# A change to a kernel

A Trainium2 kernel in raw Bass. Each change is traced through the code before it is run; then its result is given, and at the end why.

## The inputs

From the reference program:

~~~python
kernel_name = 'mk_vit_tower_cls_d1_tok_img512_r4_7e84dc'
~~~

The reference program's inputs, by name, type and shape:

~~~text
x: float32 [16, 96, 96, 3]
cls_tok: float32 [1, 1, 128]
L0_tok_conv_w: float32 [16, 16, 15, 128]
L0_tok_conv_b: float32 [128]
L0_tok_gamma: float32 [128]
L0_tok_beta: float32 [128]
L0_tok_dense_w: float32 [128, 128]
L0_tok_dense_b: float32 [128]
L0_attn_Wqkv: float32 [384, 128]
L0_attn_gamma: float32 [384]
L0_attn_beta: float32 [384]
L0_attn_Wproj: float32 [128, 128]
L0_attn_bproj: float32 [128]
L0_ffn_router_w: float32 [128, 8]
L0_ffn_w1: float32 [8, 128, 512]
L0_ffn_b1: float32 [8, 512]
L0_ffn_w2: float32 [8, 512, 128]
L0_ffn_b2: float32 [8, 128]
L0_ffn_gamma: float32 [8, 128]
L0_ffn_beta: float32 [8, 128]
~~~

## The kernel

This version passes the check below. Parts that the changes do not touch are left out, as marked.

~~~python
from contextlib import ExitStack
import numpy as np
import concourse.bass as bass
from concourse import mybir
F32 = mybir.dt.float32
BF16 = mybir.dt.bfloat16
F32R = mybir.dt.float32r
ALU = mybir.AluOpType
ACT = mybir.ActivationFunctionType
AX = mybir.AxisListType
B, IMG, CH, PATCH, D = 16, 96, 3, 16, 128
SIDE = IMG // PATCH
NP = SIDE * SIDE
NT = NP + 1
TOK = B * NT
PTOK = B * NP
TILES = -(-TOK // 128)
PAD = TILES * 128
HEADS, HD = 8, 16
E, F = 8, 512
FT = F // 128
BANK = 512
CUTS = ((0, BANK), (BANK, TOK))
PCUTS = ((0, BANK), (BANK, PTOK))
XROW = (IMG + 2) * CH
RNE = float(2 ** 23)
TIE = float(2 ** -22)
CAP = 4.0
V_B1, V_B2, V_CONVB, V_TG, V_TB, V_DENSEB, V_AG, V_AB, V_BPROJ, V_CLS, NV = 0, 32, 40, 41, 42, 43, 44, 47, 50, 51, 52
C_ID, C_CENTRE, C_NOT_LAST, C_NOT_FIRST, C_EVEN, C_ODD, C_RANK, C_TOP, C_BOTTOM, C_EPS, C_KEEP, CN = \
    0, 128, 256, 257, 258, 259, 260, 268, 269, 270, 273, 275
EPS = (1e-3, 1e-5, 1e-6)
# ... lines 33 to 49 left out
    def __init__(self, eng, sem):
        self.eng, self.sem, self.n = eng, sem, 0
    def mark(self, ins):
        self.n += 1
        ins.then_inc(self.sem, 1)
    def wait(self):
        self.eng.wait_ge(self.sem, self.n)
    def then(self, ins):
        self.mark(ins)
        self.wait()
def vit_layer(nc, consts, x, cls_tok, conv_w, conv_b, tok_g, tok_b, dense_w, dense_b, wqkv, attn_g, attn_b,
              wproj, bproj, router_w, w1, b1, w2, b2, ffn_g, ffn_b, out):
    with ExitStack() as ctx:
        def sb(name, shape, dt=F32):
            return ctx.enter_context(nc.sbuf_tensor(name, shape, dt))
        def sem(name):
            return ctx.enter_context(nc.semaphore(name))
        cst = sb("cst", [128, CN])
# ... lines 68 to 74 left out
        vecT = sb("vecT", [128, NV])
        vecC = sb("vecC", [128, NV])
        dw = sb("dw", [128, D])
        dwg = sb("dwg", [128, 2, D])
        c0 = sb("c0", [128, 2])
# ... lines 80 to 88 left out
        h0 = sb("h0", [128, 2, PTOK])
        h1 = sb("h1", [128, PTOK])
        H = sb("H", [128, B, NT])
        Hc = sb("Hc", [128, B, NT])
        wt = sb("wt", [128, 4, D])
        wtT = sb("wtT", [128, 5, D])
        wrem = sb("wrem", [128, 2, 5, D])
        wpart = sb("wpart", [128, 3, 5, D], BF16)
# ... lines 97 to 105 left out
        A = sb("A", [128, 4, B // 2, 2 * NT], BF16)
# ... lines 107 to 110 left out
        L = sb("L", [128, TILES, E])
# ... lines 112 to 118 left out
        junk = sb("junk", [128, TILES, 128], BF16)
# ... lines 120 to 126 left out
        with ExitStack() as scope:
            def room(name, shape, dt=F32):
                return scope.enter_context(nc.sbuf_tensor(name, shape, dt))
# ... lines 130 to 132 left out
            XT = room("XT", [128, 8, PTOK])
# ... lines 134 to 138 left out
        raw = sb("raw", [128, 2, E // 2, F])
        parts = sb("parts", [128, E, 4, F], F32R)
        slot_w = sb("slot_w", [128, 2, 4, F], F32R)
        cen = sb("cen", [128, 2, F])
        w2m = sb("w2m", [128, E, FT])
        w2s = sb("w2s", [128, E, FT])
        rel = sb("rel", [128, 2, TOK])
        with ExitStack() as scope:
            pre = scope.enter_context(nc.sbuf_tensor("pre", [128, 3, TOK], F32))
            pre2 = scope.enter_context(nc.sbuf_tensor("pre2", [128, 3, TOK], F32))
            spk = scope.enter_context(nc.sbuf_tensor("spk", [128, TOK], F32))
            spk2 = scope.enter_context(nc.sbuf_tensor("spk2", [128, TOK], F32))
            av0 = scope.enter_context(nc.sbuf_tensor("av0", [128, 4, 4, NT], F32))
            av = scope.enter_context(nc.sbuf_tensor("av", [128, B, NT], F32))
        hs = sb("hs", [128, 2, FT, TOK], F32R)
        X3p = sb("X3p", [128, 2, TOK], F32R)
        PS = ctx.enter_context(nc.psum_tensor("PS", [128, 8, BANK], F32))
        def wide(bank, cols):
            return PS[:, bank:bank + 2, :].rearrange("p b n -> p (b n)")[:, 0:cols]
        def halves(bank):
            return PS[:, bank:bank + 2, 0:TOK // 2]
        def in_halves(row):
            return row.rearrange("p (h n) -> p h n", h=2)
        def tile5(bank, t, rows=128):
            return PS[0:rows, bank + t // 4, (t % 4) * 128:(t % 4) * 128 + 128]
        s_cst, s_x, s_vec = sem("s_cst"), [sem("s_x0"), sem("s_x1")], sem("s_vec")
        s_halo_rows = sem("s_halo_rows")
        s_w = [[sem(f"s_shift{i}_half{m}") for i in range(5)] for m in range(2)]
        s_whalo, s_wt, s_dw, s_rw, s_w1, s_w2, s_gb = (sem(n) for n in
                                                      ("s_whalo", "s_wt", "s_dw", "s_rw", "s_w1", "s_w2", "s_gb"))
# ... lines 169 to 174 left out
        small_ps, small_sb = sem("small_ps"), sem("small_sb")
        wk_ok, conv_ps, y_ok, sq_ok = sem("wk_ok"), sem("conv_ps"), sem("y_ok"), sem("sq_ok")
        dense_ok = sem("dense_ok")
        var_ps, v_ok, root_ok, diag_ok, bc_ps = sem("var_ps"), sem("v_ok"), sem("root_ok"), sem("diag_ok"), sem("bc_ps")
        t_ps, t_sb = sem("t_ps"), sem("t_sb")
        h0_ok, h_ok = sem("h0_ok"), sem("h_ok")
        wcen_ok, wpart_ok, wrem_ok, xs_ok = sem("wcen_ok"), sem("wpart_ok"), sem("wrem_ok"), sem("xs_ok")
        w1_high, w1_low, w2_cen, w2_high, w2_low = (sem(n) for n in ("w1_high", "w1_low", "w2_cen", "w2_high", "w2_low"))
        x3p_ok, hi_ok, lo_dve, lo_pool, zg_ok = (sem(n) for n in ("x3p_ok", "hi_ok", "lo_dve", "lo_pool", "zg_ok"))
# ... lines 184 to 190 left out
        w2m_ok, out_ok, z_last = sem("w2m_ok"), sem("out_ok"), sem("z_last")
        w1_slot, w2_slot, b1_slot = ([sem(f"{n}_slot{i}") for i in range(2)] for n in ("w1", "w2", "b1"))
        g_ps, relu_ok, mm2_done, ysum_ok, turn_ps, ssq_ok, froot, z_ok, acc_ok, fch, ffac = (sem(n) for n in (
            "g_ps", "relu_ok", "mm2_done", "ysum_ok", "turn_ps", "ssq_ok", "froot", "z_ok", "acc_ok", "fch", "ffac"))
        beta_ps, beta_sb, s_out = sem("beta_ps"), sem("beta_sb"), sem("s_out")
        dve_own, pool_own, act_own = sem("dve_own"), sem("pool_own"), sem("act_own")
        def gather(copy, k):
            m, c = k // 3, k % 3
            pix = xin[:, 1 + 8 * m:9 + 8 * m, CH:CH + IMG * CH].rearrange("p r (j w c) -> p j r w c", w=PATCH, c=CH)
            return copy(own_px[:, k, :, :].rearrange("p j (r w) -> p j r w", w=PATCH), pix[:, :, :, :, c])
        block = ctx.enter_context(nc.Block())
        @block.sync
        def _(sp):
# ... lines 204 to 236 left out
            for half in range(2):
# ... lines 238 to 240 left out
                else:
                    sp.wait_ge(xt_ps, 8)
                four = slice(half * E // 2, (half + 1) * E // 2)
                nc.sync.dma_start(raw[:, 1, :, :].rearrange("p e (f d) -> p e f d", d=D),
                                  w2[four].rearrange("e (f p) d -> p e f d", p=128)).then_inc(s_w2, 16)
                nc.sync.dma_start(raw[:, 0, :, :], w1[four].rearrange("e p f -> p e f")).then_inc(s_w1, 16)
            def fill(e, slot):
                one = e if isinstance(e, int) else bass.ds(e, 1)
                src = parts[:, e, :, :] if isinstance(e, int) else parts[:, bass.ds(e, 1), :, :].rearrange("p o k f -> p (o k) f")
                nc.sync.dma_start(slot_w[:, slot, 0:2, :].bitcast(F32), src[:, 0:2, :].bitcast(F32)).then_inc(w1_slot[slot], 16)
                nc.sync.dma_start(slot_w[:, slot, 2:4, :].bitcast(F32), src[:, 2:4, :].bitcast(F32)).then_inc(w2_slot[slot], 16)
                nc.sync.dma_start(b1s[:, slot, :], vecT[:, bass.ds(e * FT + V_B1, FT)]).then_inc(b1_slot[slot], 16)
            for e in range(2):
                sp.wait_ge(w1_low, e + 1)
                sp.wait_ge(w1_high, e + 1)
                sp.wait_ge(w2_low, e + 1)
                sp.wait_ge(w2_high, e + 1)
                fill(e, e)
            sp.wait_ge(w1_low, E)
            sp.wait_ge(w1_high, E)
            sp.wait_ge(w2_low, E)
            sp.wait_ge(w2_high, E)
            with sp.Fori(0, E // 2 - 1) as i:
                for slot in range(2):
                    sp.wait_ge(mm2_done, i * (2 * FT) + (slot + 1) * FT)
                    fill(i * 2 + (slot + 2), slot)
            rows = out.rearrange("b n d -> (b n) d")
            for t in range(TILES):
                sp.wait_ge(out_ok, t + 1)
                n = min(128, TOK - 128 * t)
                nc.sync.dma_start(rows[128 * t:128 * t + n, :], acc[0:n, t, :]).then_inc(s_out, 16)
            sp.wait_ge(s_out, 16 * TILES)
        @block.gpsimd
        def _(pool):
# ... lines 275 to 288 left out
            for side, row, mask in ((2, 0, C_TOP), (3, PATCH + 1, C_BOTTOM)):
                for c in range(CH):
                    nc.gpsimd.tensor_scalar(
                        halo[:, :, c, side, :],
                        xw[:, row, 1:IMG + 1, c].rearrange("p (j w) -> p j w", w=PATCH),
                        cst[0:96, mask:mask + 1], None, ALU.mult).then_inc(halo_ok, 1)
            pool.wait_ge(small_sb, 3)
            pool.wait_ge(tails, 8)
            nc.gpsimd.tensor_scalar(H[:, :, 0], sq[:, 0:B], 0.0, vecT[:, V_CLS:V_CLS + 1], ALU.mult, ALU.add).then_inc(h_ok, 1)
            nc.gpsimd.tensor_scalar(Hc[:, :, 0], sq[:, 0:B], 0.0, vecC[:, V_CLS:V_CLS + 1], ALU.mult, ALU.add).then_inc(h_ok, 1)
            left = wtT[:, :, :]
            for part in range(2):
                pool.wait_ge(wpart_ok, part + 1)
                nc.gpsimd.tensor_tensor(wrem[:, part, :, :], left, wpart[:, part, :, :], ALU.subtract).then_inc(wrem_ok, 1)
                left = wrem[:, part, :, :]
            for e in range(E):
                at = e % (E // 2)
                if at == 0:
                    pool.wait_ge(s_w2, 16 * (e // 4 + 1))
                    pool.wait_ge(s_w1, 16 * (e // 4 + 1))
                pool.wait_ge(w2m_ok, e + 1)
                if e >= 2:
                    pool.wait_ge(w2_high, e - 1)
                nc.gpsimd.tensor_tensor(cen[:, e % 2, :].rearrange("p (f d) -> p f d", d=D),
                                        raw[:, 1, at, :].rearrange("p (f d) -> p f d", d=D),
                                        w2m[:, e, :].unsqueeze(2).to_broadcast([128, FT, D]), ALU.subtract).then_inc(w2_cen, 1)
                pool.wait_ge(w1_high, e + 1)
                nc.gpsimd.tensor_tensor(parts[:, e, 1, :], raw[:, 0, at, :], parts[:, e, 0, :].bitcast(F32),
                                        ALU.subtract).then_inc(w1_low, 1)
                pool.wait_ge(w2_high, e + 1)
                nc.gpsimd.tensor_tensor(parts[:, e, 3, :], cen[:, e % 2, :], parts[:, e, 2, :].bitcast(F32),
                                        ALU.subtract).then_inc(w2_low, 1)
            def low(e, f, begin=False):
                pool.wait_ge(hi_ok, e * FT + (f + 1))
                if not begin:
                    pool.wait_ge(mm2_done, e * FT + (f + 1 - FT))
                nc.gpsimd.tensor_tensor(hs[:, 1, f, :], rel[:, f % 2, :], hs[:, 0, f, :].bitcast(F32),
                                        ALU.subtract).then_inc(lo_pool, 1)
            def add(e):
                pool.wait_ge(z_ok, e + 2)
                gamma = gbc[:, e:e + 1, :] if isinstance(e, int) else gbc[:, bass.ds(e, 1), :]
                nc.gpsimd.tensor_tensor(zg[:, :, :], z[:, :, :], gamma.to_broadcast([128, TILES, D]), ALU.mult).then_inc(zg_ok, 1)
                pool.wait_ge(zg_ok, e + 1)
                pool.wait_ge(acc_ok, e + 1)
                nc.gpsimd.tensor_tensor(acc[:, :, :], acc[:, :, :], zg[:, :, :], ALU.add).then_inc(acc_ok, 1)
            def window(e, begin=False, end=False):
                low(e, 3, begin)
                if not begin:
                    add(e - 1)
                if not end:
                    low(e + 1, 1)
            low(0, 1, begin=True)
            pool.wait_ge(s_gb, 32)
            window(0, begin=True)
            with pool.Fori(0, E // 2 - 1) as i:
# ... lines 344 to 347 left out
        def _(pe):
# ... lines 349 to 390 left out
            def squares(n, bank):
                pe.wait_ge(sq_ok, n)
                for t in range(TILES):
                    mm = nc.tensor.matmul(PS[:, bank, t:t + 1], sq[:, 128 * t:128 * t + 128], ones[:, :], start=True, stop=True)
                mm.then_inc(var_ps, 1)
            def spread(n, bank):
                for t in range(TILES):
                    pe.wait_ge(diag_ok, TILES * (n - 1) + t + 1)
                    mm = nc.tensor.matmul(tile5(bank, t), twos[:, :], diag[:, t, :], start=True, stop=True)
                mm.then_inc(bc_ps, 1)
            pe.wait_ge(y_ok, 1)
            pe.wait_ge(dense_ok, 2)
            for v in range(2):
                for n, (a, b) in enumerate(PCUTS):
                    mm = nc.tensor.matmul(PS[:, 2 * v + n, 0:b - a], dwg[:, v, :], ysb[:, a:b], start=True, stop=True)
                mm.then_inc(t_ps, 1)
            pe.wait_ge(small_sb, 4)
            nc.tensor.matmul(PS[:, 4, 202:203], centre, c0[:, 0:1], start=True, stop=True).then_inc(small_ps, 1)
            squares(1, 6)
            pe.wait_ge(small_sb, 5)
            spread(1, 4)
            squares(2, 6)
            spread(2, 4)
            pe.wait_ge(wpart_ok, 3)
            pe.wait_ge(xs_ok, 1)
            for which, bank in ((1, 0), (0, 2), (2, 6)):
# ... lines 417 to 421 left out
            def scores(rnd, banks):
                for p in range(4):
                    pr = 4 * rnd + p
                    for half in range(2):
                        col = NT * (2 * pr + half)
                        for hp in range(4):
                            mm = nc.tensor.matmul(
                                PS[64 * half:64 * half + 64, banks[hp], 2 * NT * p:2 * NT * p + 2 * NT],
                                kvs[32 * hp:32 * hp + 32, 0, col:col + 64], qe[32 * hp:32 * hp + 32, :, col:col + NT],
                                start=True, stop=True)
                mm.then_inc(sc_ps, 1)
# ... lines 433 to 477 left out
            def exact(bank, w, x, start, stop):
                for k, (i, j) in enumerate(((0, 0), (0, 1), (1, 0))):
                    for n in range(2):
                        mm = nc.tensor.matmul(PS[:, bank + n, 0:TOK // 2], w[i], x[j][:, n * TOK // 2:(n + 1) * TOK // 2],
                                              start=start and k == 0, stop=stop and k == 2)
                return mm
            def first(slot, f):
                exact(2 * (f % 2), [slot_w[:, slot, k, 128 * f:128 * f + 128] for k in (0, 1)],
                      [X3p[:, k, :] for k in (0, 1)], True, True).then_inc(g_ps, 1)
            def second(slot, f):
                exact(4, [slot_w[:, slot, k, 128 * f:128 * f + 128] for k in (2, 3)],
                      [hs[:, k, f, :] for k in (0, 1)], f == 0, f == FT - 1).then_inc(mm2_done, 1)
            def turn_back():
                for t in range(TILES):
                    mm = nc.tensor.transpose(tile5(6, t), ysum[:, 128 * t:128 * t + 128], ident)
                mm.then_inc(turn_ps, 1)
            def window(pair, slot, begin=False, end=False):
                e = pair * 2 + slot
                for f in range(FT):
                    pe.wait_ge(relu_ok, e * FT + (f + 1))
                    if f < 2:
                        first(slot, f + 2)
                    elif not end:
                        if f == 2:
                            pe.wait_ge(w1_slot[1 - slot], pair * 16 + 16 * (1 + slot))
                        first(1 - slot, f - 2)
                    if f == 0:
                        pe.wait_ge(w2_slot[slot], pair * 16 + 16)
                        if not begin:
                            pe.wait_ge(ysum_ok, e)
                    pe.wait_ge(hi_ok, e * FT + (f + 1))
                    if f % 2:
                        pe.wait_ge(lo_pool, e * 2 + (f // 2 + 1))
                    else:
                        pe.wait_ge(lo_dve, e * 2 + (f // 2 + 1))
                    second(slot, f)
                    if f == 0 and not begin:
                        pe.wait_ge(ysum_ok, e)
                        pe.wait_ge(z_ok, e)
                        turn_back()
            pe.wait_ge(w1_slot[0], 16)
            pe.wait_ge(x3p_ok, 2)
            first(0, 0)
            first(0, 1)
            window(0, 0, begin=True)
            with pe.Fori(0, E // 2 - 1) as i:
                window(i, 1)
                window(i + 1, 0)
# ... lines 526 to 539 left out
        def _(act):
            def own_pixels(m):
                act.wait_ge(s_x[m], 16)
                for c in (0, 1):
                    gather(nc.scalar.copy, 3 * m + c).then_inc(px_act, 1)
            def evacuate(k):
                rows = 128 if k < 7 else 64
                act.wait_ge(xt_ps, k + 1)
                at = 2 * (k % 2)
                nc.scalar.copy(
                    XT[0:rows, k, :].rearrange("p (q b j) -> p b j q", j=3, b=2),
                    PS[0:rows, at:at + 2, 0:288].rearrange("p b (j q) -> p b j q", j=3)).then_inc(xt_sb, 1)
            own_pixels(0)
            evacuate(0)
            evacuate(1)
            own_pixels(1)
            for k in range(2, 8):
                evacuate(k)
            act.wait_ge(small_ps, 1)
            nc.scalar.copy(wtT[:, 0:4, :], PS[:, 5, :].rearrange("p (k c) -> p k c", k=4)).then_inc(small_sb, 1)
            act.wait_ge(small_ps, 2)
            nc.scalar.copy(vecT[:, :], PS[:, 4, 0:NV]).then_inc(small_sb, 1)
            act.wait_ge(small_ps, 3)
            nc.scalar.copy(vecC[:, :], PS[:, 4, 128:128 + NV]).then_inc(small_sb, 1)
            act.wait_ge(wcen_ok, 1)
            nc.scalar.copy(wpart[:, 0, :, :], wtT[:, :, :]).then_inc(wpart_ok, 1)
            for part in (1, 2):
                act.wait_ge(wrem_ok, part)
                nc.scalar.copy(wpart[:, part, :, :], wrem[:, part - 1, :, :]).then_inc(wpart_ok, 1)
            def high(e):
                at = e % (E // 2)
                act.wait_ge(s_w1, 16 * (e // 4 + 1))
                act.wait_ge(conv_ps, 1)
                nc.scalar.copy(parts[:, e, 0, :], raw[:, 0, at, :]).then_inc(w1_high, 1)
                act.wait_ge(w2_cen, e + 1)
                nc.scalar.copy(parts[:, e, 2, :], cen[:, e % 2, :]).then_inc(w2_high, 1)
            act.wait_ge(conv_ps, 1)
            nc.scalar.activation(ysb[:, :], wide(6, PTOK), ACT.Identity, bias=vecC[:, V_CONVB:V_CONVB + 1]).then_inc(y_ok, 1)
            act.wait_ge(tails, 8)
            act.wait_ge(h_ok, 2)
            nc.scalar.activation(sq[:, 0:PTOK], wide(6, PTOK), ACT.Square, bias=vecC[:, V_CONVB:V_CONVB + 1]).then_inc(sq_ok, 1)
            def root(n):
                act.wait_ge(v_ok, n)
                nc.scalar.activation(r_s[:, :], r_v[:, :], ACT.Sqrt).then_inc(root_ok, 1)
            act.wait_ge(small_ps, 4)
            nc.scalar.activation(c0[:, 0:1], PS[:, 4, 200:201], ACT.Identity,
                                 bias=vecT[:, V_DENSEB:V_DENSEB + 1]).then_inc(small_sb, 1)
            act.wait_ge(t_ps, 1)
            nc.scalar.copy(h0[:, 0, :], wide(0, PTOK)).then_inc(t_sb, 1)
            root(1)
            act.wait_ge(t_ps, 2)
            nc.scalar.copy(h0[:, 1, :], wide(2, PTOK)).then_inc(t_sb, 1)
            act.wait_ge(small_ps, 5)
            nc.scalar.copy(c0[:, 1:2], PS[:, 4, 202:203]).then_inc(small_sb, 1)
            act.wait_ge(h0_ok, 1)
            nc.scalar.activation(Hc[:, :, 1:NT], h1[:, :].rearrange("p (b n) -> p b n", b=B), ACT.Identity,
                                 bias=c0[:, 1:2]).then_inc(h_ok, 1)
            act.wait_ge(h_ok, 3)
            nc.scalar.activation(sq[:, 0:TOK], Hc[:, :, :].rearrange("p b n -> p (b n)"), ACT.Square).then_inc(sq_ok, 1)
            root(2)
            act.wait_ge(h0_ok, 2)
            nc.scalar.activation(H[:, :, 1:NT], ysb[:, :].rearrange("p (b n) -> p b n", b=B), ACT.Identity,
                                 bias=c0[:, 0:1]).then_inc(h_ok, 1)
            for e in range(3):
                high(e)
            act.wait_ge(bn_var, 1)
            nc.scalar.activation(bn_s[:, 0, :], bnmv[:, :, 1], ACT.Sqrt, bias=cst[:, C_EPS + 1:C_EPS + 2]).then_inc(bn_root, 1)
            act.wait_ge(bn_ok, 1)
            for which, bank in ((1, 0), (0, 2), (2, 6)):
                nc.scalar.activation(pre[:, which, :], wide(bank, TOK), ACT.Relu, scale=bn_scale[:, which:which + 1],
                                     bias=bn_shift[:, which:which + 1]).then_inc(pre_ok, 1)
            high(3)
            act.wait_ge(vt_ps, 1)
            nc.scalar.copy(vtok[:, :, :].rearrange("p r d -> p (r d)"), PS[:, 5, :].bitcast(BF16)).then_inc(vt_sb, 1)
            for e in (4, 5):
                high(e)
            act.wait_ge(h2_ok, 1)
            nc.scalar.activation(sq[:, 0:TOK], Hc[:, :, :].rearrange("p b n -> p (b n)"), ACT.Square).then_inc(sq_ok, 1)
            root(3)
            for e in (6, 7):
                high(e)
            act.wait_ge(h2t_ps, 1)
            nc.scalar.copy(acc[:, 0:4, :], PS[:, 6, :].rearrange("p (t d) -> p t d", d=D)).then_inc(acc_ok, 1)
            nc.scalar.copy(acc[0:TOK - 512, 4, :], PS[0:TOK - 512, 7, 0:D]).then_inc(z_ok, 1)
            def relu(e, slot, f, pair, begin=False):
                act.wait_ge(g_ps, e * FT + (f + 1))
                if f == 0:
                    act.wait_ge(b1_slot[slot], pair * 16 + 16)
                if not begin:
                    act.wait_ge(hi_ok, e * FT + (f - 1))
                    act.wait_ge(lo_pool if f % 2 else lo_dve, e * 2 + f // 2)
                nc.scalar.activation(in_halves(rel[:, f % 2, :]), halves(2 * (f % 2)), ACT.Relu, bias=b1s[:, slot, f:f + 1]).then_inc(relu_ok, 1)
            def statistics(e):
                act.wait_ge(turn_ps, e + 1)
                for t in range(TILES):
                    nc.scalar.activation(junk[:, t, :], tile5(6, t), ACT.Square,
                                         accum_out=ssq[:, t:t + 1]).then_inc(ssq_ok, 1)
                act.wait_ge(ssq_ok, e * TILES + TILES)
                nc.scalar.activation(f_s[:, 0, :], ssq[:, :], ACT.Sqrt, scale=1.0 / D,
                                     bias=cst[:, C_EPS + 2:C_EPS + 3]).then_inc(froot, 1)
            def scale(e):
                act.wait_ge(ffac, e + 1)
                act.wait_ge(acc_ok, e + 1)
                for t in range(TILES):
                    zt = nc.scalar.activation(z[:, t, :], tile5(6, t), ACT.Copy, scale=frw[:, t:t + 1])
                zt.then_inc(z_ok, 1)
            def window(pair, slot, begin=False, end=False):
                e = pair * 2 + slot
                relu(e, slot, 2, pair)
                if not begin:
                    statistics(e - 1)
                relu(e, slot, 3, pair)
                if not end:
                    relu(e + 1, 1 - slot, 0, pair + slot)
                if not begin:
                    scale(e - 1)
                if not end:
                    relu(e + 1, 1 - slot, 1, pair + slot)
            relu(0, 0, 0, 0, begin=True)
            relu(0, 0, 1, 0, begin=True)
            window(0, 0, begin=True)
            act.wait_ge(gap, 1)
            nc.scalar.activation(gs[:, 3, :], gs[:, 2, :], ACT.Exp).then_inc(gexp, 1)
            act.wait_ge(gexp, 1)
            nc.scalar.activation(junk[:, 0, 0:1], cst[:, C_EPS:C_EPS + 1], ACT.Sqrt).then_inc(act_own, 1)
            act.wait_ge(act_own, 1)
            with act.Fori(0, E // 2 - 1) as i:
                window(i, 1)
                window(i + 1, 0)
# ... lines 669 to 673 left out
        def _(dve):
# ... lines 675 to 682 left out
            def own_pixels(m):
                dve.wait_ge(s_x[m], 16)
                gather(nc.vector.tensor_copy, 3 * m + 2).then_inc(px_dve, 1)
            def centred(lo, hi, rows):
                own.then(nc.vector.tensor_reduce(mean8[0:rows, lo:hi], wk[0:rows, lo:hi, :], AX.X, ALU.add))
                own.then(nc.vector.tensor_scalar(nmean8[0:rows, lo:hi], mean8[0:rows, lo:hi], 1.0 / D, None, ALU.mult))
                nc.vector.tensor_tensor(wkc[0:rows, lo:hi, :], wk[0:rows, lo:hi, :],
                                        nmean8[0:rows, lo:hi].unsqueeze(2).to_broadcast([rows, hi - lo, D]),
                                        ALU.subtract).then_inc(wk_ok, hi - lo)
# ... lines 692 to 720 left out
            def row_means(e):
                dve.wait_ge(s_w2, 16 * (e // 4 + 1))
                own.then(nc.vector.tensor_reduce(w2s[:, e, :], raw[:, 1, e % (E // 2), :].rearrange("p (f d) -> p f d", d=D),
                                                 AX.X, ALU.add))
                nc.vector.tensor_scalar(w2m[:, e, :], w2s[:, e, :], 1.0 / D, None, ALU.mult).then_inc(w2m_ok, 1)
            for e in range(E // 2):
                row_means(e)
            def factor(n, bank):
                dve.wait_ge(var_ps, n)
                nc.vector.tensor_scalar(r_v[:, :], PS[:, bank, 0:TILES], 1.0 / D, EPS[n - 1], ALU.mult, ALU.add).then_inc(v_ok, 1)
                dve.wait_ge(root_ok, n)
                own.then(nc.vector.reciprocal(r_a[:, :], r_s[:, :]))
                own.then(nc.vector.tensor_tensor(r_b[:, :], r_v[:, :], r_a[:, :], ALU.mult))
                own.then(nc.vector.tensor_tensor(r_c[:, :], r_b[:, :], r_s[:, :], ALU.add))
                own.then(nc.vector.reciprocal(r_h[:, :], r_c[:, :]))
                for t in range(TILES):
                    nc.vector.tensor_scalar(diag[:, t, :], ident, r_h[:, t:t + 1], None, ALU.mult).then_inc(diag_ok, 1)
            factor(1, 6)
            dve.wait_ge(bc_ps, 1)
            dve.wait_ge(t_sb, 2)
            nc.vector.tensor_tensor(h1[:, :], wide(4, PTOK), h0[:, 1, :], ALU.mult).then_inc(h0_ok, 1)
            nc.vector.tensor_tensor(ysb[:, :], wide(4, PTOK), h0[:, 0, :], ALU.mult).then_inc(h0_ok, 1)
            factor(2, 6)
            flat_c = Hc[:, :, :].rearrange("p b n -> p (b n)")
# ... lines 745 to 780 left out
                dve.wait_ge(sc_ps, rnd + 1)
                nc.vector.tensor_scalar(A[:, :, 4 * rnd:4 * rnd + 4, :].rearrange("p g r n -> p g (r n)"),
                                        PS[:, 4 * rnd:4 * rnd + 4, 0:8 * NT], CAP, None, ALU.min).then_inc(sc_sb, 1)
            for e in range(E // 2, E):
                row_means(e)
            for rnd in range(2):
                dve.wait_ge(av_ps, rnd + 1)
                o = [PS[:, 2 * rnd + half, 0:8 * NT].rearrange("p (r e n) -> p r e n", e=2, n=NT) for half in range(2)]
# ... lines 789 to 811 left out
            def bc(col):
                return col.unsqueeze(2).to_broadcast([128, TILES, E])
# ... lines 814 to 817 left out
            def best(level, values, top, pick):
                own.then(nc.vector.tensor_reduce(top, values, AX.X, ALU.max))
                own.then(nc.vector.tensor_tensor(g[0][:, :, :], values, bc(top), ALU.is_equal))
                own.then(nc.vector.tensor_tensor(g[1][:, :, :], g[0][:, :, :], rank, ALU.mult))
                own.then(nc.vector.tensor_reduce(gs[:, 5, :], g[1][:, :, :], AX.X, ALU.max))
                own.then(nc.vector.tensor_tensor(pick, g[1][:, :, :], bc(gs[:, 5, :]), ALU.is_equal))
# ... lines 824 to 827 left out
            def close_sum(e):
                dve.wait_ge(mm2_done, e * FT + FT)
                if not (isinstance(e, int) and e == 0):
                    dve.wait_ge(turn_ps, e)
                bias = vecC[:, V_B2 + e:V_B2 + e + 1] if isinstance(e, int) else vecC[:, bass.ds(e + V_B2, 1)]
                nc.vector.scalar_tensor_tensor(in_halves(ysum[:, 0:TOK]), halves(4), bias, in_halves(X3[:, 0:TOK]), ALU.add,
                                               ALU.add).then_inc(ysum_ok, 1)
            def split(e, f, begin=False):
                dve.wait_ge(relu_ok, e * FT + (f + 1))
                if not begin:
                    dve.wait_ge(mm2_done, e * FT + (f + 1 - FT))
                nc.vector.tensor_copy(hs[:, 0, f, :], rel[:, f % 2, :]).then_inc(hi_ok, 1)
                if f % 2 == 0:
                    dve.wait_ge(hi_ok, e * FT + (f + 1))
                    nc.vector.tensor_tensor(hs[:, 1, f, :], rel[:, f % 2, :], hs[:, 0, f, :].bitcast(F32),
                                            ALU.subtract).then_inc(lo_dve, 1)
            def finish(e):
                dve.wait_ge(ssq_ok, e * TILES + TILES)
                nc.vector.tensor_scalar(f_s[:, 1, :], ssq[:, :], 1.0 / D, EPS[2], ALU.mult, ALU.add).then_inc(fch, 1)
                dve.wait_ge(froot, e + 1)
                nc.vector.reciprocal(f_s[:, 2, :], f_s[:, 0, :]).then_inc(fch, 1)
                dve.wait_ge(fch, e * 5 + 2)
                nc.vector.tensor_tensor(f_s[:, 3, :], f_s[:, 1, :], f_s[:, 2, :], ALU.mult).then_inc(fch, 1)
                dve.wait_ge(fch, e * 5 + 3)
                nc.vector.tensor_tensor(f_s[:, 4, :], f_s[:, 3, :], f_s[:, 0, :], ALU.add).then_inc(fch, 1)
                dve.wait_ge(fch, e * 5 + 4)
                nc.vector.reciprocal(f_s[:, 5, :], f_s[:, 4, :]).then_inc(fch, 1)
                dve.wait_ge(fch, e * 5 + 5)
                dve.wait_ge(z_ok, e + 1)
                gate = W8[:, :, e:e + 1] if isinstance(e, int) else W8[:, :, bass.ds(e, 1)]
                nc.vector.scalar_tensor_tensor(frw[:, :], f_s[:, 5, :], 2.0, gate.rearrange("p t o -> p (t o)"), ALU.mult,
                                               ALU.mult).then_inc(ffac, 1)
            def window(e, end=False):
                close_sum(e - 1)
                split(e, 2)
                split(e, 3)
                finish(e - 1)
                if not end:
                    split(e + 1, 0)
                    split(e + 1, 1)
            split(0, 0, begin=True)
            split(0, 1, begin=True)
            split(0, 2, begin=True)
            split(0, 3, begin=True)
            split(1, 0)
            split(1, 1)
            dve.wait_ge(gexp, 1)
            own.then(nc.vector.tensor_scalar(gs[:, 4, :], gs[:, 3, :], 1.0, None, ALU.add))
            own.then(nc.vector.reciprocal(gs[:, 5, :], gs[:, 4, :]))
            own.then(nc.vector.tensor_tensor(gs[:, 4, :], gs[:, 3, :], gs[:, 5, :], ALU.mult))
# ... lines 878 to 882 left out
                window(i * 2 + 1)
                window(i * 2 + 2)
            window(E - 1, end=True)
            close_sum(E - 1)
            dve.wait_ge(beta_ps, 1)
            dve.wait_ge(acc_ok, E)
            nc.vector.tensor_tensor(acc[:, :, :].rearrange("p t d -> p (t d)"), wide(2, PAD),
                                    acc[:, :, :].rearrange("p t d -> p (t d)"), ALU.add).then_inc(beta_sb, 1)
# ... lines 891 to 899 left out
_INS = ['x', 'cls_tok', 'L0_tok_conv_w', 'L0_tok_conv_b', 'L0_tok_gamma', 'L0_tok_beta', 'L0_tok_dense_w',
        'L0_tok_dense_b', 'L0_attn_Wqkv', 'L0_attn_gamma', 'L0_attn_beta', 'L0_attn_Wproj', 'L0_attn_bproj',
        'L0_ffn_router_w', 'L0_ffn_w1', 'L0_ffn_b1', 'L0_ffn_w2', 'L0_ffn_b2', 'L0_ffn_gamma', 'L0_ffn_beta']
def kernel(**inputs):
    import concourse.bacc as _bacc
    from concourse.bass_utils import run_bass_kernel_spmd as _run
    nc = _bacc.Bacc("TRN2", target_bir_lowering=False, num_devices=1)
    arrays = {"consts_dram": constants()}
    for name in _INS:
        arrays[f"in_{name}_dram"] = np.ascontiguousarray(inputs[name])
    args = [nc.dram_tensor(n, a.shape, F32, kind="ExternalInput").ap() for n, a in arrays.items()]
    out = nc.dram_tensor("out_dram", (B, NT, D), F32, kind="ExternalOutput").ap()
    vit_layer(nc, *args, out)
    r = _run(nc, [arrays], core_ids=[0])
    return r.results[0]["out_dram"]
~~~

## The check

Each version is built for the chip and then run in the instruction-level simulator with its race detector on. The run must end, and the outputs must be finite and agree with the reference within bounds. A version can fail by a data race, a semaphore race, a deadlock, NaN or inf, wrong values, a read of memory that it has not written, or a refusal by the build. The simulator fills memory that was never written with NaN and refuses most reads of bytes that still belong to an earlier tile.

## Change 1, to the kernel above

~~~diff
--- before.py
+++ after.py
@@ -244,26 +244,31 @@
                 nc.sync.dma_start(raw[:, 1, :, :].rearrange("p e (f d) -> p e f d", d=D),
                                   w2[four].rearrange("e (f p) d -> p e f d", p=128)).then_inc(s_w2, 16)
                 nc.sync.dma_start(raw[:, 0, :, :], w1[four].rearrange("e p f -> p e f")).then_inc(s_w1, 16)
-            def fill(e, slot):
-                one = e if isinstance(e, int) else bass.ds(e, 1)
-                src = parts[:, e, :, :] if isinstance(e, int) else parts[:, bass.ds(e, 1), :, :].rearrange("p o k f -> p (o k) f")
-                nc.sync.dma_start(slot_w[:, slot, 0:2, :].bitcast(F32), src[:, 0:2, :].bitcast(F32)).then_inc(w1_slot[slot], 16)
-                nc.sync.dma_start(slot_w[:, slot, 2:4, :].bitcast(F32), src[:, 2:4, :].bitcast(F32)).then_inc(w2_slot[slot], 16)
+            def fill_first(e, slot):
+                src = parts[:, e, 0:2, :] if isinstance(e, int) else parts[:, bass.ds(e, 1), 0:2, :].rearrange("p o k f -> p (o k) f")
+                nc.sync.dma_start(slot_w[:, slot, 0:2, :].bitcast(F32), src.bitcast(F32)).then_inc(w1_slot[slot], 16)
                 nc.sync.dma_start(b1s[:, slot, :], vecT[:, bass.ds(e * FT + V_B1, FT)]).then_inc(b1_slot[slot], 16)
+            def fill_second(e, slot):
+                src = parts[:, e, 2:4, :] if isinstance(e, int) else parts[:, bass.ds(e, 1), 2:4, :].rearrange("p o k f -> p (o k) f")
+                nc.sync.dma_start(slot_w[:, slot, 2:4, :].bitcast(F32), src.bitcast(F32)).then_inc(w2_slot[slot], 16)
             for e in range(2):
                 sp.wait_ge(w1_low, e + 1)
                 sp.wait_ge(w1_high, e + 1)
+                fill_first(e, e)
                 sp.wait_ge(w2_low, e + 1)
                 sp.wait_ge(w2_high, e + 1)
-                fill(e, e)
-            sp.wait_ge(w1_low, E)
-            sp.wait_ge(w1_high, E)
-            sp.wait_ge(w2_low, E)
-            sp.wait_ge(w2_high, E)
+                fill_second(e, e)
             with sp.Fori(0, E // 2 - 1) as i:
                 for slot in range(2):
+                    sp.wait_ge(w1_low, i * 2 + (slot + 3))
+                    sp.wait_ge(w1_high, i * 2 + (slot + 3))
+                    sp.wait_ge(g_ps, i * (2 * FT) + (slot + 1) * FT)
+                    sp.wait_ge(relu_ok, i * (2 * FT) + (slot + 1) * FT)
+                    fill_first(i * 2 + (slot + 2), slot)
+                    sp.wait_ge(w2_low, i * 2 + (slot + 3))
+                    sp.wait_ge(w2_high, i * 2 + (slot + 3))
                     sp.wait_ge(mm2_done, i * (2 * FT) + (slot + 1) * FT)
-                    fill(i * 2 + (slot + 2), slot)
+                    fill_second(i * 2 + (slot + 2), slot)
             rows = out.rearrange("b n d -> (b n) d")
             for t in range(TILES):
                 sp.wait_ge(out_ok, t + 1)
@@ -296,22 +301,23 @@
             pool.wait_ge(tails, 8)
             nc.gpsimd.tensor_scalar(H[:, :, 0], sq[:, 0:B], 0.0, vecT[:, V_CLS:V_CLS + 1], ALU.mult, ALU.add).then_inc(h_ok, 1)
             nc.gpsimd.tensor_scalar(Hc[:, :, 0], sq[:, 0:B], 0.0, vecC[:, V_CLS:V_CLS + 1], ALU.mult, ALU.add).then_inc(h_ok, 1)
-            left = wtT[:, :, :]
-            for part in range(2):
+            def remainder(part):
                 pool.wait_ge(wpart_ok, part + 1)
+                left = wrem[:, part - 1, :, :] if part else wtT[:, :, :]
                 nc.gpsimd.tensor_tensor(wrem[:, part, :, :], left, wpart[:, part, :, :], ALU.subtract).then_inc(wrem_ok, 1)
-                left = wrem[:, part, :, :]
             for e in range(E):
                 at = e % (E // 2)
                 if at == 0:
                     pool.wait_ge(s_w2, 16 * (e // 4 + 1))
-                    pool.wait_ge(s_w1, 16 * (e // 4 + 1))
                 pool.wait_ge(w2m_ok, e + 1)
                 if e >= 2:
                     pool.wait_ge(w2_high, e - 1)
                 nc.gpsimd.tensor_tensor(cen[:, e % 2, :].rearrange("p (f d) -> p f d", d=D),
                                         raw[:, 1, at, :].rearrange("p (f d) -> p f d", d=D),
                                         w2m[:, e, :].unsqueeze(2).to_broadcast([128, FT, D]), ALU.subtract).then_inc(w2_cen, 1)
+                if e < 2:
+                    remainder(e)
+                pool.wait_ge(s_w1, 16 * (e // 4 + 1))
                 pool.wait_ge(w1_high, e + 1)
                 nc.gpsimd.tensor_tensor(parts[:, e, 1, :], raw[:, 0, at, :], parts[:, e, 0, :].bitcast(F32),
                                         ALU.subtract).then_inc(w1_low, 1)
@@ -326,17 +332,17 @@
                                         ALU.subtract).then_inc(lo_pool, 1)
             def add(e):
                 pool.wait_ge(z_ok, e + 2)
+                pool.wait_ge(acc_ok, e + 1)
                 gamma = gbc[:, e:e + 1, :] if isinstance(e, int) else gbc[:, bass.ds(e, 1), :]
                 nc.gpsimd.tensor_tensor(zg[:, :, :], z[:, :, :], gamma.to_broadcast([128, TILES, D]), ALU.mult).then_inc(zg_ok, 1)
-                pool.wait_ge(zg_ok, e + 1)
-                pool.wait_ge(acc_ok, e + 1)
+                pool.wait_ge(zg_ok, e + 2)
                 nc.gpsimd.tensor_tensor(acc[:, :, :], acc[:, :, :], zg[:, :, :], ALU.add).then_inc(acc_ok, 1)
             def window(e, begin=False, end=False):
                 low(e, 3, begin)
+                if not end:
+                    low(e + 1, 1)
                 if not begin:
                     add(e - 1)
-                if not end:
-                    low(e + 1, 1)
             low(0, 1, begin=True)
             pool.wait_ge(s_gb, 32)
             window(0, begin=True)
@@ -400,13 +406,14 @@
                 mm.then_inc(bc_ps, 1)
             pe.wait_ge(y_ok, 1)
             pe.wait_ge(dense_ok, 2)
-            for v in range(2):
+            for v in (1, 0):
                 for n, (a, b) in enumerate(PCUTS):
                     mm = nc.tensor.matmul(PS[:, 2 * v + n, 0:b - a], dwg[:, v, :], ysb[:, a:b], start=True, stop=True)
                 mm.then_inc(t_ps, 1)
+                if v == 1:
+                    squares(1, 6)
             pe.wait_ge(small_sb, 4)
             nc.tensor.matmul(PS[:, 4, 202:203], centre, c0[:, 0:1], start=True, stop=True).then_inc(small_ps, 1)
-            squares(1, 6)
             pe.wait_ge(small_sb, 5)
             spread(1, 4)
             squares(2, 6)
@@ -494,17 +501,17 @@
             def window(pair, slot, begin=False, end=False):
                 e = pair * 2 + slot
                 for f in range(FT):
-                    pe.wait_ge(relu_ok, e * FT + (f + 1))
-                    if f < 2:
-                        first(slot, f + 2)
-                    elif not end:
-                        if f == 2:
-                            pe.wait_ge(w1_slot[1 - slot], pair * 16 + 16 * (1 + slot))
-                        first(1 - slot, f - 2)
+                    if f == 0 or not end:
+                        pe.wait_ge(relu_ok, e * FT + (f + 2))
                     if f == 0:
+                        first(slot, FT - 1)
                         pe.wait_ge(w2_slot[slot], pair * 16 + 16)
                         if not begin:
                             pe.wait_ge(ysum_ok, e)
+                    elif not end:
+                        if f == 1:
+                            pe.wait_ge(w1_slot[1 - slot], pair * 16 + 16 * (1 + slot))
+                        first(1 - slot, f - 1)
                     pe.wait_ge(hi_ok, e * FT + (f + 1))
                     if f % 2:
                         pe.wait_ge(lo_pool, e * 2 + (f // 2 + 1))
@@ -512,13 +519,14 @@
                         pe.wait_ge(lo_dve, e * 2 + (f // 2 + 1))
                     second(slot, f)
                     if f == 0 and not begin:
-                        pe.wait_ge(ysum_ok, e)
                         pe.wait_ge(z_ok, e)
                         turn_back()
             pe.wait_ge(w1_slot[0], 16)
             pe.wait_ge(x3p_ok, 2)
             first(0, 0)
             first(0, 1)
+            pe.wait_ge(relu_ok, 1)
+            first(0, 2)
             window(0, 0, begin=True)
             with pe.Fori(0, E // 2 - 1) as i:
                 window(i, 1)
@@ -553,71 +561,96 @@
             evacuate(0)
             evacuate(1)
             own_pixels(1)
-            for k in range(2, 8):
+            for k in range(2, 6):
                 evacuate(k)
+            act.wait_ge(s_cst, 16)
+            nc.scalar.activation(junk[:, 0, 0:1], cst[:, C_EPS:C_EPS + 1], ACT.Sqrt).then_inc(act_own, 1)
+            evacuate(6)
+            evacuate(7)
             act.wait_ge(small_ps, 1)
             nc.scalar.copy(wtT[:, 0:4, :], PS[:, 5, :].rearrange("p (k c) -> p k c", k=4)).then_inc(small_sb, 1)
             act.wait_ge(small_ps, 2)
             nc.scalar.copy(vecT[:, :], PS[:, 4, 0:NV]).then_inc(small_sb, 1)
             act.wait_ge(small_ps, 3)
             nc.scalar.copy(vecC[:, :], PS[:, 4, 128:128 + NV]).then_inc(small_sb, 1)
-            act.wait_ge(wcen_ok, 1)
-            nc.scalar.copy(wpart[:, 0, :, :], wtT[:, :, :]).then_inc(wpart_ok, 1)
-            for part in (1, 2):
-                act.wait_ge(wrem_ok, part)
-                nc.scalar.copy(wpart[:, part, :, :], wrem[:, part - 1, :, :]).then_inc(wpart_ok, 1)
-            def high(e):
-                at = e % (E // 2)
+            def bf16_part(part):
+                if part:
+                    act.wait_ge(wrem_ok, part)
+                src = wrem[:, part - 1, :, :] if part else wtT[:, :, :]
+                nc.scalar.copy(wpart[:, part, :, :], src).then_inc(wpart_ok, 1)
+            def means(e):
+                act.wait_ge(s_w2, 16 * (e // 4 + 1))
+                for f in range(FT):
+                    m = nc.scalar.activation(junk[:, f, :], raw[:, 1, e % (E // 2), 128 * f:128 * f + 128], ACT.Identity,
+                                             scale=1.0 / D, accum_out=w2m[:, e, f:f + 1])
+                m.then_inc(w2m_ok, 1)
+            def high_first(e):
                 act.wait_ge(s_w1, 16 * (e // 4 + 1))
-                act.wait_ge(conv_ps, 1)
-                nc.scalar.copy(parts[:, e, 0, :], raw[:, 0, at, :]).then_inc(w1_high, 1)
+                nc.scalar.copy(parts[:, e, 0, :], raw[:, 0, e % (E // 2), :]).then_inc(w1_high, 1)
+            def high_second(e):
                 act.wait_ge(w2_cen, e + 1)
                 nc.scalar.copy(parts[:, e, 2, :], cen[:, e % 2, :]).then_inc(w2_high, 1)
             act.wait_ge(conv_ps, 1)
+            act.wait_ge(small_sb, 3)
             nc.scalar.activation(ysb[:, :], wide(6, PTOK), ACT.Identity, bias=vecC[:, V_CONVB:V_CONVB + 1]).then_inc(y_ok, 1)
             act.wait_ge(tails, 8)
             act.wait_ge(h_ok, 2)
             nc.scalar.activation(sq[:, 0:PTOK], wide(6, PTOK), ACT.Square, bias=vecC[:, V_CONVB:V_CONVB + 1]).then_inc(sq_ok, 1)
+            act.wait_ge(wcen_ok, 1)
+            bf16_part(0)
+            act.wait_ge(small_ps, 4)
+            nc.scalar.activation(c0[:, 0:1], PS[:, 4, 200:201], ACT.Identity,
+                                 bias=vecT[:, V_DENSEB:V_DENSEB + 1]).then_inc(small_sb, 1)
             def root(n):
                 act.wait_ge(v_ok, n)
                 nc.scalar.activation(r_s[:, :], r_v[:, :], ACT.Sqrt).then_inc(root_ok, 1)
-            act.wait_ge(small_ps, 4)
-            nc.scalar.activation(c0[:, 0:1], PS[:, 4, 200:201], ACT.Identity,
-                                 bias=vecT[:, V_DENSEB:V_DENSEB + 1]).then_inc(small_sb, 1)
+            high_first(0)
             act.wait_ge(t_ps, 1)
-            nc.scalar.copy(h0[:, 0, :], wide(0, PTOK)).then_inc(t_sb, 1)
+            nc.scalar.copy(h0[:, 1, :], wide(2, PTOK)).then_inc(t_sb, 1)
+            high_second(0)
             root(1)
             act.wait_ge(t_ps, 2)
-            nc.scalar.copy(h0[:, 1, :], wide(2, PTOK)).then_inc(t_sb, 1)
+            nc.scalar.copy(h0[:, 0, :], wide(0, PTOK)).then_inc(t_sb, 1)
             act.wait_ge(small_ps, 5)
             nc.scalar.copy(c0[:, 1:2], PS[:, 4, 202:203]).then_inc(small_sb, 1)
+            high_first(1)
             act.wait_ge(h0_ok, 1)
+            act.wait_ge(small_sb, 5)
             nc.scalar.activation(Hc[:, :, 1:NT], h1[:, :].rearrange("p (b n) -> p b n", b=B), ACT.Identity,
                                  bias=c0[:, 1:2]).then_inc(h_ok, 1)
             act.wait_ge(h_ok, 3)
             nc.scalar.activation(sq[:, 0:TOK], Hc[:, :, :].rearrange("p b n -> p (b n)"), ACT.Square).then_inc(sq_ok, 1)
+            bf16_part(1)
+            high_second(1)
             root(2)
             act.wait_ge(h0_ok, 2)
             nc.scalar.activation(H[:, :, 1:NT], ysb[:, :].rearrange("p (b n) -> p b n", b=B), ACT.Identity,
                                  bias=c0[:, 0:1]).then_inc(h_ok, 1)
-            for e in range(3):
-                high(e)
+            bf16_part(2)
+            for e in (2, 3):
+                high_first(e)
+                high_second(e)
             act.wait_ge(bn_var, 1)
             nc.scalar.activation(bn_s[:, 0, :], bnmv[:, :, 1], ACT.Sqrt, bias=cst[:, C_EPS + 1:C_EPS + 2]).then_inc(bn_root, 1)
             act.wait_ge(bn_ok, 1)
             for which, bank in ((1, 0), (0, 2), (2, 6)):
                 nc.scalar.activation(pre[:, which, :], wide(bank, TOK), ACT.Relu, scale=bn_scale[:, which:which + 1],
                                      bias=bn_shift[:, which:which + 1]).then_inc(pre_ok, 1)
-            high(3)
+            means(4)
+            high_first(4)
+            high_second(4)
+            means(5)
             act.wait_ge(vt_ps, 1)
             nc.scalar.copy(vtok[:, :, :].rearrange("p r d -> p (r d)"), PS[:, 5, :].bitcast(BF16)).then_inc(vt_sb, 1)
-            for e in (4, 5):
-                high(e)
+            high_first(5)
+            high_second(5)
+            for e in (6, 7):
+                means(e)
+                high_first(e)
+                high_second(e)
             act.wait_ge(h2_ok, 1)
             nc.scalar.activation(sq[:, 0:TOK], Hc[:, :, :].rearrange("p b n -> p (b n)"), ACT.Square).then_inc(sq_ok, 1)
             root(3)
-            for e in (6, 7):
-                high(e)
             act.wait_ge(h2t_ps, 1)
             nc.scalar.copy(acc[:, 0:4, :], PS[:, 6, :].rearrange("p (t d) -> p t d", d=D)).then_inc(acc_ok, 1)
             nc.scalar.copy(acc[0:TOK - 512, 4, :], PS[0:TOK - 512, 7, 0:D]).then_inc(z_ok, 1)
@@ -639,30 +672,31 @@
                                      bias=cst[:, C_EPS + 2:C_EPS + 3]).then_inc(froot, 1)
             def scale(e):
                 act.wait_ge(ffac, e + 1)
-                act.wait_ge(acc_ok, e + 1)
+                act.wait_ge(zg_ok, e + 1)
                 for t in range(TILES):
                     zt = nc.scalar.activation(z[:, t, :], tile5(6, t), ACT.Copy, scale=frw[:, t:t + 1])
                 zt.then_inc(z_ok, 1)
             def window(pair, slot, begin=False, end=False):
                 e = pair * 2 + slot
-                relu(e, slot, 2, pair)
+                relu(e, slot, 3, pair)
                 if not begin:
                     statistics(e - 1)
-                relu(e, slot, 3, pair)
                 if not end:
                     relu(e + 1, 1 - slot, 0, pair + slot)
+                    relu(e + 1, 1 - slot, 1, pair + slot)
                 if not begin:
                     scale(e - 1)
                 if not end:
-                    relu(e + 1, 1 - slot, 1, pair + slot)
+                    relu(e + 1, 1 - slot, 2, pair + slot)
             relu(0, 0, 0, 0, begin=True)
             relu(0, 0, 1, 0, begin=True)
+            relu(0, 0, 2, 0)
             window(0, 0, begin=True)
             act.wait_ge(gap, 1)
             nc.scalar.activation(gs[:, 3, :], gs[:, 2, :], ACT.Exp).then_inc(gexp, 1)
             act.wait_ge(gexp, 1)
-            nc.scalar.activation(junk[:, 0, 0:1], cst[:, C_EPS:C_EPS + 1], ACT.Sqrt).then_inc(act_own, 1)
-            act.wait_ge(act_own, 1)
+            nc.scalar.activation(junk[:, 0, 0:1], cst[:, C_EPS:C_EPS + 1], ACT.Sqrt).then_inc(zg_ok, 1)
+            act.wait_ge(zg_ok, 1)
             with act.Fori(0, E // 2 - 1) as i:
                 window(i, 1)
                 window(i + 1, 0)
@@ -737,8 +771,9 @@
                     nc.vector.tensor_scalar(diag[:, t, :], ident, r_h[:, t:t + 1], None, ALU.mult).then_inc(diag_ok, 1)
             factor(1, 6)
             dve.wait_ge(bc_ps, 1)
+            dve.wait_ge(t_sb, 1)
+            nc.vector.tensor_tensor(h1[:, :], wide(4, PTOK), h0[:, 1, :], ALU.mult).then_inc(h0_ok, 1)
             dve.wait_ge(t_sb, 2)
-            nc.vector.tensor_tensor(h1[:, :], wide(4, PTOK), h0[:, 1, :], ALU.mult).then_inc(h0_ok, 1)
             nc.vector.tensor_tensor(ysb[:, :], wide(4, PTOK), h0[:, 0, :], ALU.mult).then_inc(h0_ok, 1)
             factor(2, 6)
             flat_c = Hc[:, :, :].rearrange("p b n -> p (b n)")
@@ -781,8 +816,6 @@
                 dve.wait_ge(sc_ps, rnd + 1)
                 nc.vector.tensor_scalar(A[:, :, 4 * rnd:4 * rnd + 4, :].rearrange("p g r n -> p g (r n)"),
                                         PS[:, 4 * rnd:4 * rnd + 4, 0:8 * NT], CAP, None, ALU.min).then_inc(sc_sb, 1)
-            for e in range(E // 2, E):
-                row_means(e)
             for rnd in range(2):
                 dve.wait_ge(av_ps, rnd + 1)
                 o = [PS[:, 2 * rnd + half, 0:8 * NT].rearrange("p (r e n) -> p r e n", e=2, n=NT) for half in range(2)]
@@ -858,19 +891,21 @@
                 nc.vector.scalar_tensor_tensor(frw[:, :], f_s[:, 5, :], 2.0, gate.rearrange("p t o -> p (t o)"), ALU.mult,
                                                ALU.mult).then_inc(ffac, 1)
             def window(e, end=False):
-                close_sum(e - 1)
-                split(e, 2)
                 split(e, 3)
+                if not end:
+                    split(e + 1, 0)
                 finish(e - 1)
                 if not end:
-                    split(e + 1, 0)
                     split(e + 1, 1)
-            split(0, 0, begin=True)
-            split(0, 1, begin=True)
-            split(0, 2, begin=True)
-            split(0, 3, begin=True)
+                close_sum(e)
+                if not end:
+                    split(e + 1, 2)
+            for f in range(FT):
+                split(0, f, begin=True)
             split(1, 0)
             split(1, 1)
+            close_sum(0)
+            split(1, 2)
             dve.wait_ge(gexp, 1)
             own.then(nc.vector.tensor_scalar(gs[:, 4, :], gs[:, 3, :], 1.0, None, ALU.add))
             own.then(nc.vector.reciprocal(gs[:, 5, :], gs[:, 4, :]))
@@ -883,7 +918,6 @@
                 window(i * 2 + 1)
                 window(i * 2 + 2)
             window(E - 1, end=True)
-            close_sum(E - 1)
             dve.wait_ge(beta_ps, 1)
             dve.wait_ge(acc_ok, E)
             nc.vector.tensor_tensor(acc[:, :, :].rearrange("p t d -> p (t d)"), wide(2, PAD),
~~~

### Trace

1. Hunks in order.
 - SP: `fill` becomes `fill_first` (w1 slot, b1s) and `fill_second`; new waits on `g_ps`, `relu_ok`.
 - Pool: `remainder(part)` moves into the expert loop; `s_w1` wait moves; `add` waits `zg_ok` at `e + 2`; `low(e + 1, 1)` precedes `add`.
 - PE: dense order v = 1, 0 with `squares(1, 6)` between; FFN `first` runs three f ahead.
 - ACT: early Sqrt into `junk` on `act_own`; `means` for experts 4..7; split `high`; reordered head; `scale` waits `zg_ok`; later Sqrt increments `zg_ok`.
 - DVE: `t_sb` waits split, row means 4..7 removed, `window` reordered, `close_sum(0)` early and the tail `close_sum(E - 1)` gone.

2. SP slots. For expert e in slot e%2, `fill_first(e+2)` waits `g_ps` and `relu_ok` at 4(e+1). i=0, slot 0: 4; i=2, slot 1: 24, for e=5. Order of `first` is (0,0),(0,1),(0,2),(0,3),(1,0)..., so `g_ps` 4(e+1) covers every read of that w1 slot; `relu_ok` 4(e+1) covers b1s. `w1_low` is waited at e+3, the count for expert e+2. `fill_second` keeps `mm2_done` at 4(e+1). Each slot semaphore has one DMA in flight, since its predecessor was consumed. PE expects w1_slot[0] >= 32 at pair 0, slot 1: the second fill.

3. New operand: `parts[:, bass.ds(e, 1), 0:2, :].rearrange("p o k f -> p (o k) f")`. Merging o of stride 4F with k count 2 is not a contiguous merge. o has count 1, and `gate.rearrange("p t o -> p (t o)")` in the passing kernel likewise merges a size-1 dim whose neighbour's stride does not match. No refusal is visible.

4. Pool and ACT weight parts: could moving the remainder deadlock? Pool e=0: cen, then `wpart_ok` 1. ACT gives it after Square 1, with no Pool need beyond `h_ok` 2, already issued. Then ACT `high_first(0)`, `t_ps` 1, `high_second(0)` on `w2_cen` 1, already given. Pool e=1: cen, then `wpart_ok` 2; ACT reaches `bf16_part(1)` after Square 2 and before `high_second(1)`, needing only `wrem_ok` 1. `h0_ok` 1 comes from DVE `factor(1)`, which needs root(1), not Pool. `bf16_part(2)` gets `wrem_ok` 2. No cycle. `wrem[0]` read by Pool in part 1 is ordered because `wpart_ok` 2 follows ACT's `wait_ge(wrem_ok, 1)`.

5. Scope reuse: cen is now written before Pool's `wpart_ok` waits. The lost ordering is against ACT's wtT/wpart copies, which are not scope buffers; evacuations are still covered by `small_sb` 3, and DVE centring by `w2m_ok`, issued after it. ACT's first write to parts still follows `conv_ps` 1.

6. Dense order. v=1 writes banks 2,3, `t_ps` 1; ACT copies `wide(2, PTOK)` to h0[1]. `squares(1, 6)` overwrites bank 6 after `sq_ok` 1, so both ACT reads of banks 6,7 are complete. v=0 fills banks 0,1 and `t_ps` 2 feeds h0[0]. DVE reads h0[1] at `t_sb` 1 and h0[0] at 2, matching; its overwrite of ysb follows `t_sb` 2, so the v=0 matmul has read ysb. PE's col 202 in bank 4 waits `small_sb` 4; spread waits 5.

7. `means`: four Identity activations with `accum_out` into w2m, scale 1/128. Does the accumulator start over? `statistics` reuses ssq each expert with no clear, so yes. w2m_ok 1..4 come from DVE before `factor(1)`, and ACT's 5 comes after `bn_ok`, so increments cannot swap. junk is rewritten by means(5): `high_second(4)` waited `w2_cen` 5, which follows `w2m_ok` 5. The same holds for 6 and 7. The early Sqrt on junk is not waited on through `act_own`; ScalarE's queue is strict FIFO per the Trainium skill's PSUM page, though issue order alone is not completion. However evacuate(6), (7) follow it, and `small_ps` 3 comes back before the `vecC` copy, as far as printed; `high_second` round trips also return through Pool before means(4). The count of `s_cst` DMAs is left out.

8. `first` against PSUM. Window e: f=0 waits `relu_ok` 4e+2, writes (e,3) in banks 2,3, last read by relu(e,1). f=1 waits 4e+3, (e+1,0) in banks 0,1 after relu(e,2). f=2 waits 4e+4; f=3 waits 4e+5 for (e+1,2). All match. At e=7 only f=0 waits, but `hi_ok` 32 before the last second follows relu(7,3), protecting banks 2,3 for beta.

9. Cycle check, middle window e=3. ACT: relu(3,3) needs `g_ps` 16, given at PE f=0. statistics(2) needs `turn_ps` 3: `ysum_ok` 3 came from DVE window 2, `z_ok` 3 from scale(1) in ACT window 2. relu(4,0) needs `g_ps` 17 (PE f=1), `lo_dve` 8 from split(3,2) in DVE window 2. relu(4,1) needs `hi_ok` 16, `lo_pool` 8 from low(3,3). DVE split(4,0) precedes finish(2), giving `ffac` 3. scale(2) needs `zg_ok` 3 = 1 + add(0), add(1). relu(4,2) needs `g_ps` 19; PE f=3 asks relu_ok 17, reached. close_sum(3) needs `mm2_done` 16 and `turn_ps` 3. split(4,2) needs `relu_ok` 19. No loop.

10. First trip: DVE split(0,0..3), split(1,0), (1,1), close_sum(0), split(1,2) all rest on ACT relus up to (1,2), placed before ACT's `gap` wait. Pool low(0,3), low(1,1) have no `gap` need. Last trip: window(7,end) runs close_sum(7), replacing the removed tail call.

11. `zg_ok`: ACT's Sqrt makes 1; could Pool's increment meet `wait_ge(zg_ok, 1)`? add(0) needs `z_ok` 2, given only by scale(0) after that wait. add(e) waits e+2 after its own multiply, and `acc_ok` e+1 protects zg. scale(e) at `zg_ok` e+1 means add(e-1) has read z. Tail uses in Pool and ACT are left out.

12. rel reuse: relu(e,2) waits `hi_ok` 4e+1 and `lo_dve` 2e+1; relu(e,3) waits 4e+2 and `lo_pool` 2e+1. ysum reuse in close_sum(e) waits `turn_ps` e; banks 4,5 reuse waits `ysum_ok` e in PE f=0, which also covers the removed second wait.

13. Forecast: no fault follows from printed lines. The riskiest new access is the early overwrite of the w1 slot and b1s, closed by `sp.wait_ge(g_ps, ...)` and `sp.wait_ge(relu_ok, ...)`. Residual doubt rests on hidden `act_own`, `zg_ok` and `s_cst` uses. A pass is expected.

Verdict before the run: it passes the check (chance of passing: 84 in 100).

### Result

The version passed the check.

## Why change 1 passed

A near version failed with a data race:

~~~text
RaceCondition: Single-core race (core 0)
READ(vecC) without proper synchronization with prior op WRITE(vecC) which is Activation instruction #15, but this READ is only synchronized with Activation instructions through #14.
Prior Instruction I-1122 : ACT TensorCopy wait:S[small_ps]>=3 out=[dt.float32@vecC_set:[[52, 128], [1, 52]]] in=[dt.float32@PS_set+2176:[[4096, 128], [1, 52]]]  update:S[small_sb]++1
Current Instruction I-1124 : ACT Activation wait:S[conv_ps]>=1 out=[dt.float32@ysb_set:[[576, 128], [1, 576]]] in=[dt.float32@PS_set+3072:[[4096, 128], [1, 576]], dt.float32@vecC_set+40:[[52, 128], [1, 1]], 1, 0] func=ActivationFunctionType.Identity  update:S[y_ok]++1
~~~

From that version to this one (the hunks that bear on the fault; 7 others are left out):

~~~diff
--- before.py
+++ after.py
@@ -588,4 +592,5 @@
                 nc.scalar.copy(parts[:, e, 2, :], cen[:, e % 2, :]).then_inc(w2_high, 1)
             act.wait_ge(conv_ps, 1)
+            act.wait_ge(small_sb, 3)
             nc.scalar.activation(ysb[:, :], wide(6, PTOK), ACT.Identity, bias=vecC[:, V_CONVB:V_CONVB + 1]).then_inc(y_ok, 1)
             act.wait_ge(tails, 8)
~~~

The easiest break is at the head of the ACT block. `vecC` is written by `nc.scalar.copy(vecC[:, :], ...)`, the third `small_sb` increment, and read as the bias of the `ysb` activation.

The kernel before the change had no direct wait for that pair. ACT then ran the `wpart` copies, and `act.wait_ge(wrem_ok, part)` returned only after Pool's `pool.wait_ge(small_sb, 3)`. The change moves those copies behind the `ysb` and Square activations, so the `ysb` read loses this indirect order. `act.wait_ge(small_sb, 3)` orders that read directly; Square's read still had an order through `act.wait_ge(h_ok, 2)`, since Pool writes `H` and `Hc` after `small_sb` 3.

The near version lacks that line. Its message names the pair: I-1122 writes `vecC` as Activation instruction #15, and I-1124, which itself waits only `conv_ps`>=1, is synchronized with Activation instructions only through #14.

The message decides the case: a same-engine read on ScalarE needs a wait covering its producer, or an explicit drain between the two. The Trainium skill's VectorE page agrees, reporting a ScalarE accumulator output read stale as the next operation's `scale`; a bias read of a copied tile is not run there.

The added `small_sb` 5 wait looks redundant: `h0_ok` 1 follows `bc_ps` 1, and PE spreads only after `pe.wait_ge(small_sb, 5)`.

On a chip. No chip run of this version is shown, and a pass in the simulator leaves that open.

The trace in hindsight. The forecast was right, but the trace never tested the `vecC` bias read. Step 4 followed the moved weight parts for deadlock and for the order of `wrem[0]`, and step 5 cited `small_sb` 3 only for the evacuations; neither asked which order the removed `wrem_ok` waits had given ACT. Step 13 ranked the early w1 refill as riskiest, which is sound but is not where the near version broke.

Steps 2, 8, 9, 11 and 12 recount correctly.

Step 7 leaned on unprinted `small_ps` and `s_cst` producers, and step 11 on the unprinted tail. The pass settles the doubts about `act_own`, `zg_ok` and `s_cst` in the simulator.

To carry over. When a block that waits on another engine is moved later in a queue, list the earlier writes on its own engine that its wait had also covered. Check that each read now placed ahead of the block has a wait reaching its producer's increment, or an explicit drain between the two.
